# A change to a kernel

A Trainium2 kernel in Tile for eight cores. Each change is traced through the code before it is run; then its result is given, and at the end why.

## The reference

~~~python
import numpy as np
import jax
import jax.numpy as jnp
def _softmax(x, axis=-1):
    return jax.nn.softmax(x, axis=axis)
def _gelu(x):
    return jax.nn.gelu(x, approximate=True)
def _silu(x):
    return jax.nn.silu(x)
def _sigmoid(x):
    return jax.nn.sigmoid(x)
def _layernorm(x, axis=-1, eps=1e-5):
    m = jnp.mean(x, axis=axis, keepdims=True)
    v = jnp.var(x, axis=axis, keepdims=True)
    return (x - m) / jnp.sqrt(v + eps)
def _scatter_add(tgt, idx, src, axis=0):
    return tgt.at[idx].add(src)
def _segment_sum(src, seg, n):
    return jax.ops.segment_sum(src, seg, n)
kernel_name = 'mk_adj_preln_d1_adj_512_4799a3'
def setup_float32(seed: int = 0):
    np.random.seed(seed)
    _w = jnp.asarray
    def _rec_inputs():
        import jax
        import jax.numpy as jnp
        _gk = jax.random.key(0)
        x = -0.0002928 + 1 * jax.random.normal(jax.random.fold_in(_gk, 1), (8192, 512), jnp.float32)
        _a = jax.random.bernoulli(jax.random.fold_in(_gk, 2), 0.000488281, (8192, 8192))
        _a = jnp.logical_or(_a, jnp.swapaxes(_a, -1, -2))
        _a = jnp.logical_or(_a, jnp.eye(8192, dtype=bool))
        _af = _a.astype(jnp.float32)
        _af = _af * jax.random.uniform(jax.random.fold_in(_gk, 3), (8192, 8192), jnp.float32, 0.05, 5.41998)
        adj = _af
        return x, adj
    x, adj = _rec_inputs()
    def _L0_gnn_setup():
        import jax, jax.numpy as jnp
        import numpy as np
        N = 8192
        D = 512
        EPS = 1e-12
        key = jax.random.key(0)
        k1, k2 = jax.random.split(key)
        cur = jax.random.normal(k1, (N, D), dtype=jnp.float32)
        incidence_m = jax.random.normal(k2, (N, N), dtype=jnp.float32)
        return {'cur': cur, 'incidence_m': incidence_m}
    _L0_gnn_all = _L0_gnn_setup()
    _L0_gnn_in = {k: v for k, v in _L0_gnn_all.items() if k in ()}
    del _L0_gnn_all
    return {
        "x": x,
        "adj": adj,
    }
def reference_float32(x, adj):
    import jax
    import jax.numpy as jnp
    def _L0_gnn_ref(cur, incidence_m):
        import jax, jax.numpy as jnp
        import numpy as np
        N = 8192
        D = 512
        EPS = 1e-12
        mask = incidence_m > 0
        head = jax.lax.stop_gradient(mask.astype(incidence_m.dtype))
        head = head / jnp.maximum(jnp.sqrt(jnp.sum(head * head, axis=-1, keepdims=True)), EPS)
        inc = incidence_m + head
        edge_fea = inc @ cur
        edge_degree = jnp.sum(inc, axis=-1, keepdims=True)
        return edge_fea / edge_degree
    h = jnp.maximum(_layernorm(x, axis=-1), 0.0)
    x = x + _L0_gnn_ref(h, adj)
    return x
_drawn_inputs = setup_float32
def setup_float32(seed=0):
    import zlib
    import numpy as np
    out = dict(_drawn_inputs(seed))
    spreads = {}
    factors = {}
    for name, (base, spread) in spreads.items():
        noise = np.random.default_rng([zlib.crc32(name.encode()), seed]).standard_normal(out[name].shape)
        drawn = base * np.exp(spread * noise) if base else spread * noise
        out[name] = jnp.asarray(drawn.astype(out[name].dtype))
    for name, factor in factors.items():
        out[name] = (out[name] * factor).astype(out[name].dtype)
    return out
def setup_inputs():
    return {k: jnp.asarray(v).astype(jnp.bfloat16) for k, v in setup_float32(0).items()}
def reference(**inputs):
    out = reference_float32(**{k: v.astype(jnp.float32) for k, v in inputs.items()})
    return jax.tree.map(lambda v: v.astype(jnp.bfloat16), out)
~~~

## The kernel

This version passes the check below.

~~~python
import concourse.bass as bass
from concourse import mybir
AF = mybir.ActivationFunctionType
ALU = mybir.AluOpType
BF = mybir.dt.bfloat16
F16 = mybir.dt.float16
F32 = mybir.dt.float32
U32 = mybir.dt.uint32
ET = mybir.EngineType
GROUPS = [list(range(8))]
NB = 8
def input_shard_spec():
    return {
        "x": (("core_a", "core_b", "hbm"), None),
        "adj": (("core_a", "core_b", "hbm"), None),
    }
def kernel(tc, ins, outs):
    nc = tc.nc
    x, adj, out = ins["x"], ins["adj"], outs[0]
    adj_v = adj[:, :].rearrange("(i m c e) (r q f) -> m e q c i r f", i=4, m=4, c=32, e=2, r=8, q=4)
    out_v = out[:, :].rearrange("(r i m c e) d -> m e i c r d", r=8, i=4, m=4, c=32, e=2)
    x_v = x[:, :].rearrange("(i m c e) d -> m i c e d", i=4, m=4, c=32, e=2)
    with (
        tc.sbuf_pool(name="one", bufs=1) as one,
        tc.sbuf_pool(name="work", bufs=2) as wk,
        tc.psum_pool(name="ps", bufs=2) as pp,
    ):
        nc.scalar.preload_act_table_set("sqrt_and_others")
        xs = one.tile([128, 8, 512], BF, name="xs")
        A, S, SQ, RP, DEG, AT, PS = {}, {}, {}, {}, {}, {}, {}
        tiny = one.tile([128, 1], F32, name="tiny")
        nc.vector.memset(tiny[:], -1.1754944e-38)
        epsc = one.tile([128, 1], F32, name="epsc")
        nc.vector.memset(epsc[:], 1e-5)
        half = one.tile([128, 1], F32, name="half")
        nc.vector.memset(half[:], 4096.0)
        Bq = one.tile([128, 128], BF, name="Bq")
        nc.gpsimd.memset(Bq[:], 1.0)
        for q in range(4):
            v = Bq[32 * q:32 * q + 32, :].rearrange("p (b i) -> p b i", b=4)
            nc.gpsimd.affine_select(out=v, in_=v, compare_op=ALU.is_equal, fill=0.0, base=0,
                                    pattern=[[0, 4], [-1, 32]], channel_multiplier=1)
        sel = one.tile([128, 2, 4], F32, name="sel")
        nc.vector.memset(sel[:], 0.0)
        for q in range(4):
            nc.vector.memset(sel[32 * q:32 * q + 32, :, q:q + 1], 1.0)
        Ht = [one.tile([128, 8, 512], BF, name=f"H{t}") for t in range(8)]
        def load(b, eng):
            if b not in A:
                A[b] = wk.tile([128, 4, 8, 256], BF, name="a", bufs=3)
            for i in range(4):
                for q in range(4):
                    eng.dma_start(out=A[b][32 * q:32 * q + 32, i], in_=adj_v[b // 2, b % 2, q, :, i])
        def flat(b, i):
            return A[b][:, i].rearrange("p r f -> p (r f)")
        def junk():
            return pp.tile([128, 2048], F32, name="junk", bufs=1)
        def sign(b, i, cnt):
            nc.scalar.activation(junk()[:], flat(b, i), AF.Sign, bias=tiny[:], accum_out=cnt[:, i:i + 1])
        def dve_count(b, i, cnt):
            j = wk.tile([128, 2048], BF, name="hd", bufs=3)
            nc.vector.tensor_scalar(out=j[:], in0=flat(b, i), scalar1=0.0, scalar2=0.0, op0=ALU.is_gt, op1=ALU.add,
                                    accum_out=cnt[:, i:i + 1])
            nc.vector.tensor_scalar(out=cnt[:, i:i + 1], in0=cnt[:, i:i + 1], scalar1=2.0, scalar2=-2048.0,
                                    op0=ALU.mult, op1=ALU.add)
        def count_cast(cnt):
            ch = wk.tile([128, 4], F16, name="ch")
            nc.vector.tensor_copy(out=ch[:], in_=cnt[:])
            return ch
        def count_mm(b, ch):
            pc = pp.tile([128, 4], F32, name="pc", bufs=1)
            nc.tensor.matmul(pc[:], Bq[:], ch[:], start=True, stop=True)
            SQ[b] = wk.tile([128, 4], F32, name="sq", bufs=3)
            nc.scalar.activation(SQ[b][:], pc[:], AF.Sqrt, bias=half[:], scale=0.5)
        def recip_s(b):
            S[b] = wk.tile([128, 4], F32, name="s", bufs=3)
            nc.vector.tensor_scalar(out=S[b][:], in0=SQ[b][:], scalar1=1e-12, scalar2=None, op0=ALU.max)
            nc.vector.reciprocal(S[b][:], S[b][:])
        def asum(b, i):
            if i == 0:
                RP[b] = wk.tile([128, 4], F32, name="rp", bufs=3)
            nc.scalar.activation(junk()[:], flat(b, i), AF.Copy, accum_out=RP[b][:, i:i + 1])
        HD = {}
        def p_head(b, m):
            HD[b, m] = hd = wk.tile([128, 4, 8, 64], BF, name="hd", bufs=3)
            for i in range(4):
                nc.vector.tensor_scalar(out=hd[:, i], in0=A[b][:, i, :, 64 * m:64 * m + 64], scalar1=0.0,
                                        scalar2=S[b][:, i:i + 1], op0=ALU.is_gt, op1=ALU.mult)
        def p_add(b, m):
            hd = HD[b, m]
            nc.vector.tensor_tensor(out=hd[:], in0=A[b][:, :, :, 64 * m:64 * m + 64], in1=hd[:], op=ALU.add)
        def p_tr(b, m):
            AT[b, m] = wk.tile([128, 8, 128], U32, name="AT", bufs=9)
            nc.vector.transpose(out=AT[b, m][:].rearrange("p r (i c) -> p i r c", i=4),
                                in_=HD.pop((b, m))[:].bitcast(U32))
        def mm(b, m, e, d0=0, d1=512):
            if m == 0 and e == 0 and (b, d0) not in PS:
                PS[b, d0] = pp.tile([128, 512], F32, name="ps", bufs=2)
            for r in range(8):
                w = AT[b, m][:, r, :].bitcast(BF).rearrange("p (i e) -> p i e", e=2)
                nc.tensor.matmul(PS[b, d0][:, :d1 - d0], w[:, :, e], Ht[2 * m + e][:, r, d0:d1],
                                 start=(m + e + r == 0), stop=(m == 3 and e == 1 and r == 7))
        def deg_prep(b):
            hl2 = wk.tile([128, 2, 4], BF, name="hl2")
            nc.vector.tensor_copy(out=hl2[:, 0, :], in_=RP[b][:])
            nc.vector.tensor_tensor(out=hl2[:, 1, :], in0=RP[b][:], in1=hl2[:, 0, :], op=ALU.subtract)
            return hl2
        def deg_mm(b, hl2):
            pd = pp.tile([128, 2, 4], F32, name="pd", bufs=1)
            nc.tensor.matmul(pd[:].rearrange("p a b -> p (a b)"), Bq[:], hl2[:].rearrange("p a b -> p (a b)"),
                             start=True, stop=True)
            return pd
        def deg_fin(b, pd):
            dj = wk.tile([128, 2, 4], F32, name="dj")
            d1 = wk.tile([128, 1], F32, name="d1")
            deg = wk.tile([128, 1], F32, name="deg")
            nc.vector.tensor_tensor_reduce(out=dj[:, 0, :], in0=SQ[b][:], in1=sel[:, 0, :],
                                           scale=1.0, scalar=0.0, op0=ALU.mult, op1=ALU.add, accum_out=d1[:])
            nc.vector.tensor_tensor_reduce(out=dj[:], in0=pd[:], in1=sel[:],
                                           scale=1.0, scalar=d1[:], op0=ALU.mult, op1=ALU.add, accum_out=deg[:])
            nc.vector.reciprocal(deg[:], deg[:])
            DEG[b] = deg
        def fin(b, d0=0, d1=512):
            n = d1 - d0
            o = wk.tile([128, n], BF, name=f"o{n}")
            nc.vector.scalar_tensor_tensor(out=o[:], in0=PS[b, d0][:, :n], scalar=DEG[b][:], in1=xs[:, b, d0:d1],
                                           op0=ALU.mult, op1=ALU.add)
            recv = wk.tile([128, 8, n], BF, name="recv")
            with tc.collective(replica_groups=GROUPS, sems=1, shared_outs=[recv[:]]) as cc:
                inc = cc.remote_dma_broadcast_einops(recv[:], o[:], remote_sem=cc.sems[0],
                                                     repeat="R p f -> S p R f")
                cc.wait_inc(cc.sems[0], inc, acquire=[recv[:]])
            eng = nc.sync if b >= 6 else nc.gpsimd
            for i in range(4):
                eng.dma_start(out=out_v[b // 2, b % 2, i][:, :, d0:d1], in_=recv[32 * i:32 * i + 32])
        with tc.manual_schedule(engines={ET.PE, ET.DVE, ET.Activation, ET.SP}):
            for m in range(0, 4, 2):
                for i in range(4):
                    nc.sync.dma_start(
                        out=xs[32 * i:32 * i + 32, 2 * m:2 * m + 4, :].rearrange("c (m e) d -> c m (e d)", m=2),
                        in_=x_v[m:m + 2, i].rearrange("m c e d -> c m (e d)"))
            load(0, nc.sync)
            load(1, nc.sync)
            st = one.tile([128, 8, 6], F32, name="st")
            mv = one.tile([128, 8, 2], F32, name="mv")
            rstd = one.tile([128, 8], F32, name="rstd")
            A[2] = wk.tile([128, 4, 8, 256], BF, name="a", bufs=3)
            hl = A[2][:].rearrange("p i (e x r) f -> p (i e) x (r f)", e=2, x=2)[:, :, 0]
            ev = []
            def at(t, f, *args):
                ev.append((t, len(ev), f, args))
            def run():
                for _, _, f, args in sorted(ev, key=lambda v: v[:2]):
                    f(*args)
                ev.clear()
            CNT, HL2 = {}, {}
            def warm(n):
                PS[1, 0] = pp.tile([128, 512], F32, name="ps", bufs=2)
                for _ in range(n):
                    nc.tensor.matmul(PS[1, 0][:], Bq[:], xs[:, 0, :], start=True, stop=True)
            def do_sign(b, i, on_dve=False):
                if i == 0:
                    CNT[b] = wk.tile([128, 4], F32, name="cnt", bufs=3)
                (dve_count if on_dve else sign)(b, i, CNT[b])
            def do_count_cast(b):
                CNT[b] = count_cast(CNT[b])
            def do_count_mm(b):
                count_mm(b, CNT.pop(b))
                recip_s(b)
            def do_count(b):
                do_count_cast(b)
                do_count_mm(b)
            def do_deg_prep(b):
                HL2[b] = deg_prep(b)
            def do_deg(b):
                deg_fin(b, deg_mm(b, HL2.pop(b)))
            def piece(t, b, m):
                at(t, p_head, b, m)
                at(t + 2.2, p_add, b, m)
                at(t + 4.6, p_tr, b, m)
            def piece_now(t, b, m):
                at(t, p_head, b, m)
                at(t + 0.001, p_add, b, m)
                at(t + 0.002, p_tr, b, m)
            for t in range(8):
                nc.vector.bn_stats(out=st[:, t, :], in_=xs[:, t, :])
            for t in range(8):
                nc.vector.bn_aggr(out=mv[:, t, :], in_=st[:, t, :])
            do_sign(0, 0)
            nc.scalar.activation(rstd[:], mv[:, :, 1], AF.Sqrt, bias=epsc[:])
            do_sign(0, 1, True)
            nc.vector.reciprocal(rstd[:], rstd[:])
            for t in range(8):
                nc.vector.tensor_scalar(out=hl[:, t, :], in0=xs[:, t, :], scalar1=mv[:, t, 0:1],
                                        scalar2=rstd[:, t:t + 1], op0=ALU.subtract, op1=ALU.mult)
            with tc.collective(replica_groups=GROUPS, sems=8, shared_outs=[h[:] for h in Ht]) as cc:
                def send(t):
                    nc.vector.tensor_scalar(out=hl[:, t, :], in0=hl[:, t, :], scalar1=0.0, scalar2=None, op0=ALU.max)
                    inc = cc.remote_dma_broadcast_einops(Ht[t][:], hl[:, t, :], remote_sem=cc.sems[t],
                                                         repeat="R p f -> S p R f")
                    cc.wait_inc(cc.sems[t], inc, acquire=[Ht[t][:]])
                at(19, do_sign, 0, 2)
                at(20.5, do_sign, 0, 3, True)
                at(21.5, do_count, 0)
                for i in range(3):
                    at((21.4, 24, 26)[i], do_sign, 1, i)
                at(22.7, p_head, 0, 0)
                at(23.8, send, 0)
                at(24, send, 1)
                at(26.6, do_sign, 1, 3, True)
                at(27.8, do_count_cast, 1)
                at(27.9, p_add, 0, 0)
                at(29.0, p_tr, 0, 0)
                at(29.1, do_count_mm, 1)
                at(34.1, load, 2, nc.sync)
                at(22.5, warm, 15)
                piece_now(30.1, 1, 0)
                for t in range(2, 8):
                    at(27.95 if t < 4 else 34.0, send, t)
                at(30.4, mm, 0, 0, 0)
                at(32.5, mm, 0, 0, 1)
                run()
            for k, (m, b) in enumerate(((1, 0), (1, 1), (2, 0), (2, 1), (3, 0), (3, 1))):
                piece_now(35 + 3.6 * k, b, m)
            for m in range(4):
                for b in range(2):
                    for e in range(2):
                        if m + b > 0:
                            at(30.4 + 8.4 * m + 4.2 * b + 2.1 * e, mm, b, m, e)
            for i in range(4):
                at(32 + 2 * i, asum, 0, i)
                at(40 + 2 * i, asum, 1, i)
                at((48, 50, 52, 58)[i], do_sign, 2, i, i == 3)
                at(60 + 2 * i, do_sign, 3, i)
            at(50, load, 3, nc.sync)
            at(59.6, do_count, 2)
            at(68, do_count, 3)
            for b in range(2):
                at(48 + b, do_deg_prep, b)
                at(62.5 + 0.3 * b, do_deg, b)
            def T(b):
                return 64.2 + 16.8 * (b - 2)
            for b in range(2, NB):
                for m in range(4):
                    if b == 2 and m < 2:
                        piece_now(60 + 3.6 * m, b, m)
                    else:
                        piece(T(b) - 12 + 4.2 * m if b > 2 else 60 + 3.6 * m, b, m)
                    if b < NB - 1:
                        for e in range(2):
                            at(T(b) + 4.2 * m + 2.1 * e, mm, b, m, e)
                    else:
                        for e in range(2):
                            for d in range(2):
                                at(T(b) + 8.4 * d + 2.1 * m + 1.05 * e, mm, b, m, e, 256 * d, 256 * d + 256)
                for i in range(4):
                    at((T(b) + 0.8 if b < NB - 1 else T(b) - 8) + 2 * i, asum, b, i)
                    if b >= 4:
                        at(T(b) - 26 + 2 * i, do_sign, b, i)
                if b >= 4:
                    at(T(b) - 14.5, do_count, b)
                    at(T(b) - 45, load, b, nc.sync)
                at(T(b) + (10 if b < NB - 1 else 1), do_deg_prep, b)
                at(T(b) + (14.6 if b < NB - 1 else 3), do_deg, b)
            for b in range(NB - 1):
                at(T(b + 1) + 0.3 if b > 0 else 63.6, fin, b)
            at(T(NB - 1) + 8.5, fin, NB - 1, 0, 256)
            at(T(NB - 1) + 17, fin, NB - 1, 256, 512)
            run()
~~~

## The check

Each version is built for the chip and then run in the instruction-level simulator with its race detector on. The run must end, and the outputs must be finite and agree with the reference within bounds. A version can fail by a data race, a semaphore race, a deadlock, NaN or inf, wrong values, a read of memory that it has not written, or a refusal by the build. The simulator fills memory that was never written with NaN and refuses most reads of bytes that still belong to an earlier tile. Tile gives a tile its slot at its first write; tiles of one tag take their slots in the order in which the code first writes them, while other ready work may be reordered; a deadlock over slots is found when the kernel is built.

## Change 1, to the kernel above

~~~diff
--- before.py
+++ after.py
@@ -63,43 +63,46 @@
                                     accum_out=cnt[:, i:i + 1])
             nc.vector.tensor_scalar(out=cnt[:, i:i + 1], in0=cnt[:, i:i + 1], scalar1=2.0, scalar2=-2048.0,
                                     op0=ALU.mult, op1=ALU.add)
-        def count_cast(cnt):
+        def count_cast(cnt, i0=0, i1=4):
             ch = wk.tile([128, 4], F16, name="ch")
-            nc.vector.tensor_copy(out=ch[:], in_=cnt[:])
+            nc.vector.tensor_copy(out=ch[:, i0:i1], in_=cnt[:, i0:i1])
             return ch
-        def count_mm(b, ch):
+        def count_mm(b, ch, i0=0, i1=4):
             pc = pp.tile([128, 4], F32, name="pc", bufs=1)
-            nc.tensor.matmul(pc[:], Bq[:], ch[:], start=True, stop=True)
-            SQ[b] = wk.tile([128, 4], F32, name="sq", bufs=3)
-            nc.scalar.activation(SQ[b][:], pc[:], AF.Sqrt, bias=half[:], scale=0.5)
-        def recip_s(b):
-            S[b] = wk.tile([128, 4], F32, name="s", bufs=3)
-            nc.vector.tensor_scalar(out=S[b][:], in0=SQ[b][:], scalar1=1e-12, scalar2=None, op0=ALU.max)
-            nc.vector.reciprocal(S[b][:], S[b][:])
+            nc.tensor.matmul(pc[:, i0:i1], Bq[:], ch[:, i0:i1], start=True, stop=True)
+            if i0 == 0:
+                SQ[b] = wk.tile([128, 4], F32, name="sq", bufs=3)
+            nc.scalar.activation(SQ[b][:, i0:i1], pc[:, i0:i1], AF.Sqrt, bias=half[:], scale=0.5)
+        def recip_s(b, i0=0, i1=4):
+            if i0 == 0:
+                S[b] = wk.tile([128, 4], F32, name="s", bufs=3)
+            nc.vector.tensor_scalar(out=S[b][:, i0:i1], in0=SQ[b][:, i0:i1], scalar1=1e-12, scalar2=None, op0=ALU.max)
+            nc.vector.reciprocal(S[b][:, i0:i1], S[b][:, i0:i1])
         def asum(b, i):
             if i == 0:
                 RP[b] = wk.tile([128, 4], F32, name="rp", bufs=3)
             nc.scalar.activation(junk()[:], flat(b, i), AF.Copy, accum_out=RP[b][:, i:i + 1])
         HD = {}
-        def p_head(b, m):
-            HD[b, m] = hd = wk.tile([128, 4, 8, 64], BF, name="hd", bufs=3)
-            for i in range(4):
-                nc.vector.tensor_scalar(out=hd[:, i], in0=A[b][:, i, :, 64 * m:64 * m + 64], scalar1=0.0,
+        def p_head(b, m, i0=0, i1=4):
+            if (b, m) not in HD:
+                HD[b, m] = wk.tile([128, 4, 8, 64], BF, name="hd", bufs=3)
+            for i in range(i0, i1):
+                nc.vector.tensor_scalar(out=HD[b, m][:, i], in0=A[b][:, i, :, 64 * m:64 * m + 64], scalar1=0.0,
                                         scalar2=S[b][:, i:i + 1], op0=ALU.is_gt, op1=ALU.mult)
-        def p_add(b, m):
-            hd = HD[b, m]
-            nc.vector.tensor_tensor(out=hd[:], in0=A[b][:, :, :, 64 * m:64 * m + 64], in1=hd[:], op=ALU.add)
-        def p_tr(b, m):
-            AT[b, m] = wk.tile([128, 8, 128], U32, name="AT", bufs=9)
-            nc.vector.transpose(out=AT[b, m][:].rearrange("p r (i c) -> p i r c", i=4),
-                                in_=HD.pop((b, m))[:].bitcast(U32))
-        def mm(b, m, e, d0=0, d1=512):
-            if m == 0 and e == 0 and (b, d0) not in PS:
+        def p_add(b, m, i0=0, i1=4):
+            hd = HD[b, m][:, i0:i1]
+            nc.vector.tensor_tensor(out=hd, in0=A[b][:, i0:i1, :, 64 * m:64 * m + 64], in1=hd, op=ALU.add)
+        def p_tr(b, m, i0=0, i1=4):
+            if (b, m) not in AT:
+                AT[b, m] = wk.tile([128, 8, 128], U32, name="AT", bufs=9)
+            nc.vector.transpose(out=AT[b, m][:].rearrange("p r (i c) -> p i r c", i=4)[:, i0:i1],
+                                in_=HD[b, m][:, i0:i1].bitcast(U32))
+        def mm(b, m, e, r, d0=0, d1=512):
+            if m + e + r == 0 and (b, d0) not in PS:
                 PS[b, d0] = pp.tile([128, 512], F32, name="ps", bufs=2)
-            for r in range(8):
-                w = AT[b, m][:, r, :].bitcast(BF).rearrange("p (i e) -> p i e", e=2)
-                nc.tensor.matmul(PS[b, d0][:, :d1 - d0], w[:, :, e], Ht[2 * m + e][:, r, d0:d1],
-                                 start=(m + e + r == 0), stop=(m == 3 and e == 1 and r == 7))
+            w = AT[b, m][:, r, :].bitcast(BF).rearrange("p (i e) -> p i e", e=2)
+            nc.tensor.matmul(PS[b, d0][:, :d1 - d0], w[:, :, e], Ht[2 * m + e][:, r, d0:d1],
+                             start=(m + e + r == 0), stop=(m == 3 and e == 1 and r == 7))
         def deg_prep(b):
             hl2 = wk.tile([128, 2, 4], BF, name="hl2")
             nc.vector.tensor_copy(out=hl2[:, 0, :], in_=RP[b][:])
@@ -162,14 +165,11 @@
                 if i == 0:
                     CNT[b] = wk.tile([128, 4], F32, name="cnt", bufs=3)
                 (dve_count if on_dve else sign)(b, i, CNT[b])
-            def do_count_cast(b):
-                CNT[b] = count_cast(CNT[b])
-            def do_count_mm(b):
-                count_mm(b, CNT.pop(b))
-                recip_s(b)
-            def do_count(b):
-                do_count_cast(b)
-                do_count_mm(b)
+            CH = {}
+            def do_cast(b, i0=0, i1=4):
+                CH[b, i0] = count_cast(CNT[b], i0, i1)
+            def do_cmm(b, i0=0, i1=4):
+                count_mm(b, CH.pop((b, i0)), i0, i1)
             def do_deg_prep(b):
                 HL2[b] = deg_prep(b)
             def do_deg(b):
@@ -201,69 +201,86 @@
                     cc.wait_inc(cc.sems[t], inc, acquire=[Ht[t][:]])
                 at(19, do_sign, 0, 2)
                 at(20.5, do_sign, 0, 3, True)
-                at(21.5, do_count, 0)
+                at(21.5, do_cast, 0)
+                at(21.6, do_cmm, 0)
+                at(22.2, recip_s, 0)
                 for i in range(3):
                     at((21.4, 24, 26)[i], do_sign, 1, i)
                 at(22.7, p_head, 0, 0)
                 at(23.8, send, 0)
                 at(24, send, 1)
+                at(25, p_add, 0, 0)
                 at(26.6, do_sign, 1, 3, True)
-                at(27.8, do_count_cast, 1)
-                at(27.9, p_add, 0, 0)
-                at(29.0, p_tr, 0, 0)
-                at(29.1, do_count_mm, 1)
-                at(34.1, load, 2, nc.sync)
-                at(22.5, warm, 15)
-                piece_now(30.1, 1, 0)
-                for t in range(2, 8):
-                    at(27.95 if t < 4 else 34.0, send, t)
-                at(30.4, mm, 0, 0, 0)
-                at(32.5, mm, 0, 0, 1)
+                at(27.8, do_cast, 1)
+                at(27.9, do_cmm, 1)
+                at(28, p_tr, 0, 0)
+                at(22.5, warm, 14)
+                at(29, recip_s, 1)
+                at(29.1, p_head, 1, 0)
+                at(29.2, send, 2)
+                at(29.3, send, 3)
+                at(29.4, p_add, 1, 0)
+                at(29.5, p_tr, 1, 0)
+                for t in range(4, 8):
+                    at(29.6, send, t)
                 run()
+            at(32, load, 2, nc.sync)
             for k, (m, b) in enumerate(((1, 0), (1, 1), (2, 0), (2, 1), (3, 0), (3, 1))):
-                piece_now(35 + 3.6 * k, b, m)
+                piece_now(34.5 + 3.6 * k, b, m)
+            def mms(t, b, m, e):
+                for r in range(8):
+                    at(t + 0.263 * r, mm, b, m, e, r)
             for m in range(4):
                 for b in range(2):
                     for e in range(2):
-                        if m + b > 0:
-                            at(30.4 + 8.4 * m + 4.2 * b + 2.1 * e, mm, b, m, e)
+                        mms(30.4 + 8.4 * m + 4.2 * b + 2.1 * e, b, m, e)
             for i in range(4):
                 at(32 + 2 * i, asum, 0, i)
                 at(40 + 2 * i, asum, 1, i)
                 at((48, 50, 52, 58)[i], do_sign, 2, i, i == 3)
                 at(60 + 2 * i, do_sign, 3, i)
             at(50, load, 3, nc.sync)
-            at(59.6, do_count, 2)
-            at(68, do_count, 3)
+            for i0, i1, t in ((0, 3, 56.5), (3, 4, 59.2)):
+                at(t, do_cast, 2, i0, i1)
+                at(t + 0.1, do_cmm, 2, i0, i1)
+                at(t + 0.9, recip_s, 2, i0, i1)
+            for m in range(3):
+                for f in (p_head, p_add, p_tr):
+                    at(57.5 if m == 0 else 60.2 + m, f, 2, m, 0, 3)
+                    at(60.3 + m, f, 2, m, 3, 4)
             for b in range(2):
                 at(48 + b, do_deg_prep, b)
-                at(62.5 + 0.3 * b, do_deg, b)
+                at(54.1 + 0.3 * b, do_deg, b)
             def T(b):
-                return 64.2 + 16.8 * (b - 2)
+                return 64.0 + 16.8 * (b - 2)
             for b in range(2, NB):
                 for m in range(4):
-                    if b == 2 and m < 2:
-                        piece_now(60 + 3.6 * m, b, m)
-                    else:
-                        piece(T(b) - 12 + 4.2 * m if b > 2 else 60 + 3.6 * m, b, m)
-                    if b < NB - 1:
-                        for e in range(2):
-                            at(T(b) + 4.2 * m + 2.1 * e, mm, b, m, e)
-                    else:
-                        for e in range(2):
+                    if b > 2:
+                        piece(T(b) - 12 + 4.2 * m, b, m)
+                    elif m == 3:
+                        piece_now(T(b) + 5, b, m)
+                    for e in range(2):
+                        if b < NB - 1:
+                            mms(T(b) + 4.2 * m + 2.1 * e, b, m, e)
+                        else:
                             for d in range(2):
-                                at(T(b) + 8.4 * d + 2.1 * m + 1.05 * e, mm, b, m, e, 256 * d, 256 * d + 256)
+                                for r in range(8):
+                                    at(T(b) + 8.4 * d + 2.1 * m + 1.05 * e + 0.13 * r, mm, b, m, e, r,
+                                       256 * d, 256 * d + 256)
                 for i in range(4):
                     at((T(b) + 0.8 if b < NB - 1 else T(b) - 8) + 2 * i, asum, b, i)
                     if b >= 4:
                         at(T(b) - 26 + 2 * i, do_sign, b, i)
+                if b >= 3:
+                    at(T(b) - 15.6, do_cast, b)
+                    at(T(b) - 15.5, do_cmm, b)
+                    at(T(b) - 12.2, recip_s, b)
                 if b >= 4:
-                    at(T(b) - 14.5, do_count, b)
                     at(T(b) - 45, load, b, nc.sync)
                 at(T(b) + (10 if b < NB - 1 else 1), do_deg_prep, b)
                 at(T(b) + (14.6 if b < NB - 1 else 3), do_deg, b)
             for b in range(NB - 1):
-                at(T(b + 1) + 0.3 if b > 0 else 63.6, fin, b)
+                at(T(b + 1) + 0.3 if b > 0 else 60.25, fin, b)
             at(T(NB - 1) + 8.5, fin, NB - 1, 0, 256)
             at(T(NB - 1) + 17, fin, NB - 1, 256, 512)
             run()
~~~

### Trace

1. Hunks in order.
 - `count_cast`, `count_mm`, `recip_s` take a column range `i0:i1`. They touch tags `ch`, `pc` (one PSUM bank), `sq`, `s`; `sq` and `s` are allocated only at `i0 == 0`.
 - `p_head`, `p_add`, `p_tr` take the same range. `HD` and `AT` are now tested for the key before allocation, and `HD` is no longer popped; tags `hd` (3) and `AT` (9).
 - `mm` emits one `r` per call; tag `ps` (2).
 - `do_count*` become `do_cast`/`do_cmm` with a dict `CH`; `CNT` is not popped.
 - First run: new times, `warm` 14, sends 4..7 at 29.6, mm of (0,0) and `load(2)` moved after the collective.
 - Second run: `mms`, split counting of b=2, split pieces of b=2, `T` starts at 64.0, counting for `b >= 3` is in the loop, new times for `do_deg` and `fin(0)`.

2. Column-range helpers. For b=2 the calls are (0,3) and (3,4). `ch[:, i0:i1]` is written and then `count_mm` reads exactly `ch[:, i0:i1]`; `pc[:, i0:i1]` likewise. Does a second `ch` tile with only column 3 written expose columns 0..2? No reader takes them. `SQ[2]` and `S[2]` come from the first call and are filled by the second. PSUM stays junk 4 banks, pc 1, pd 1, ps 2, which makes 8.

3. Counting of b=2. Signs run at 48, 50, 52 and the DVE count at 58. The cast of 0:3 is at 56.5, cmm 56.6, recip 57.4, `p_head(2,0,0,3)` 57.5. The cast of column 3 is at 59.2, after 58; recip 60.1, head of column 3 at 60.3. Each read follows its write.

4. `hd` slots. `HD[2,0]` lives from 57.5 to 60.3, the junk of `dve_count(2,3)` takes a second slot at 58, `HD[2,1]` the third at 61.2, and `HD[2,2]` at 62.2 reuses a slot whose accessors are all earlier. `HD[3,0]` at 68.8 and `HD[2,3]` at 69.0 need slots last used by 62.3. Later pieces overlap by two tiles. Does keeping `HD` entries hold a slot? The keys are distinct and no later access uses an old key.

5. `AT` slots. The eight tiles of b=0,1 and `AT[2,0]` at 57.5 fill nine. `AT[2,1]` at 61.2 needs `AT[0,0]`, whose matmuls end near 34.4. `AT[2,3]` at 69.002 precedes its matmuls at 64.0 + 12.6 = 76.6. The slice `[:, i0:i1]` on the `p i r c` view selects the block i, so parts 0:3 and 3:4 fill the tile before mm(2,0) at 64.0.

6. `mms` order. The offset 0.263*7 = 1.841 is below 2.1, so each (m,e) group stays whole; for b=7, 0.13*7 = 0.91 is below 1.05, and half d=0 ends at 8.26, before 8.4 and before `fin` at 8.5. `start` falls on m+e+r = 0 alone. `PS[1,0]` from `warm` is reused by mm(1,...), whose first matmul sets `start`; as the Trainium skill's PSUM page states, that clears the bank's written bits and overwrites.

7. `ps` slots: mm(0) ends at 59.54 and `fin(0)` is at 60.25, before mm(2) at 64.0. mm(1) ends at 63.74 and `fin(1)` is at 64.3, before mm(3) at 80.8. `do_deg` at 54.1 and 54.4 follows `deg_prep` at 48 and 49 and the asums, which end at 46; `DEG[0]` is set before `fin(0)`.

8. Moved load: `A[2]` holds `hl` until the sends at 29.6. `load(2)` at 32 is traced in the second run, after every send, so it is ordered behind those reads of the same tile. mm(0,0) now follows the collective, with every `wait_inc` recorded before it. `load(4)` is at 97.6 - 45 = 52.6, just after the last read of `A[1]` at 52.501.

9. First-run counting: the b=0 signs end at 20.5 and the cast is at 21.5; for b=1, 26.6 and 27.8. `recip_s` at 22.2 and 29 precedes `p_head` at 22.7 and 29.1. For b=4, signs run at 97.6 - 26 = 71.6 up to 77.6, cast 82.0, recip 85.4, head 85.6. That order holds, and each later b shifts all of it by 16.8.

10. Counting of b=3. Signs still come from `at(60 + 2 * i, do_sign, 3, i)`: 60, 62, 64, 66. The cast is now `at(T(b) - 15.6, do_cast, b)` under `if b >= 3`. T(3) = 64.0 + 16.8 = 80.8, so the cast is at 65.2 and `do_cmm` at 65.3. Is column 3 written before 65.2? `run()` sorts by time, so the calls go sign i=2 (64), cast (65.2), cmm (65.3), sign i=3 (66). The cast uses the default range 0:4 and reads `cnt[:, 0:4]`. The earlier line `at(68, do_count, 3)` came after 66; it is removed.

11. Can a dependency rescue it? Tile derives dependencies from traced order, so the later sign is ordered behind the cast as a write after a read, never before it. DVE and Activation orders are manual as well. No cycle arises: the sign waits on the cast, which needs only the first three signs. `CNT[3]` is the fourth tile of tag `cnt` with `bufs=3`, so it takes the slot of `CNT[0]`; its column 3 has had no write by this tile and holds the earlier tile's bytes or the fill.

12. Weighing. Ranges, slots, matmul order and the moved load close. The read of `cnt[:, 3:4]` of b=3 at 65.2, ahead of its only writer at 66, is certain on every schedule and is met at the cast itself, before any wrong norm could reach an output. The forecast is a read of memory that its tile never wrote.

Verdict before the run: it reads memory that it has not written, or goes out of bounds (chance of passing: 3 in 100).

### Result

The version read memory that it had not written, or went out of bounds.

~~~text
concourse.bass_interp.WorkerFailure: Worker process crashed during simulation: 2 (exit code 1), 3 (exit code 1), 4 (exit code 1), 5 (exit code 1), 6 (exit code 1), 7 (exit code 1), 8 (exit code 1)
Worker 2 raised RuntimeError: Attempt to read data for sbuf tensor cnt_585 (id: 73) accessed memory that's potentially conflicting with
- cnt_195 (line 166, id: 26)
(The other workers' errors are in this exception's `raised`, and on stderr.)
~~~

## Trying a fix

Step 10 found this: the b=3 cast reads column 3 at 65.2, before its sign at 66. In the message `cnt_585` is likely `CNT[3]` and `cnt_195` the slot's earlier tile. A repair can put cast and matmul after 66, before `recip_s` at 68.6; signs can stay.

~~~diff
--- before.py
+++ after.py
@@ -273,6 +273,6 @@
                         at(T(b) - 26 + 2 * i, do_sign, b, i)
                 if b >= 3:
-                    at(T(b) - 15.6, do_cast, b)
-                    at(T(b) - 15.5, do_cmm, b)
+                    at(T(b) - 14.5, do_cast, b)
+                    at(T(b) - 14.4, do_cmm, b)
                     at(T(b) - 12.2, recip_s, b)
                 if b >= 4:
~~~

For b=3 the cast moves to 66.3 and the matmul to 66.4, after the last sign at 66 and before `recip_s` at 68.6 and the head at 68.8. For later blocks the signs end at T(b) - 20. Slots of `cnt`, `ch`, `pc` and `sq` keep their order, and no wait cycle arises. The remaining risk is a second fault, hidden until now, in the split pieces or the moved load; the counts for both close. Chance of passing: 88 in 100.

The patched version passed the check.

The run confirms that a cast at 66.3 and a matmul at 66.4 pass the check; the patched version was not run on a chip. The patch cures the fault: the last of the four counts is now issued before the read. It keeps every part of the change. For b=4 to 7, which had no fault, it also moves both calls 1.1 later, leaving 2.2 instead of 3.3 before `recip_s`. No other printed place needs mending. Moving these two calls is not the only repair: timing the fourth sign of b=3 before 65.2 would also put the write ahead of the read.

## Why change 1 failed

The deciding rule comes from the check's own text: the simulator refuses most reads of bytes that still belong to an earlier tile, this cast's read among them. Issue order in `run()` is the sorted time, with ties in the order of the `at` calls, so a consumer must sort after every producer of the columns it reads. Before the change, `at(68, do_count, 3)` came after the sign at 66.

On a chip (not run), the same issue order would feed an old count into the norm of the quarter of block 3's rows that column 3 stands for, so the norms of those rows would be wrong.

The trace in hindsight. The forecast was right. Step 10 decided it, and step 11 added the slot reuse and closed the rescue, since a later write is ordered behind an earlier read. Recounted and holding: 59.541 and 63.741 for the ends of mm(0) and mm(1), 8.26 for the first half of b=7, 52.6 against 52.501 for `load(4)`, 82.0 after 77.6 for b=4. The patched version keeps the split counting of b=2, the slot reuse and the moved load examined in steps 2 to 8, so those doubts close in the simulator.

To carry over. When a special-case call in a time-sorted schedule is folded into a loop formula, compute the formula for the folded index and compare it with the last writer of every column it reads, above all where that index's producers keep their own hand-set times.
